# A change to a kernel

A Trainium2 kernel in raw Bass. Each change is traced through the code before it is run; then its result is given, and at the end why.

## The inputs

From the reference program:

~~~python
kernel_name = 'mk_prb_d2_jaxref_r8_0c3c84'
~~~

The reference program's inputs, by name, type and shape:

~~~text
L0_attn_x: float32 [8, 512, 128]
L0_attn_Q: float32 [64, 128, 16]
L0_attn_K: float32 [64, 128, 16]
L0_attn_V: float32 [64, 128, 16]
L0_attn_W: float32 [128, 64, 16]
L0_ffn_router_weight: float32 [32, 128]
L0_ffn_e_score_bias: float32 [32]
L0_ffn_gate_up_proj: float32 [32, 128, 128]
L0_ffn_down_proj: float32 [32, 128, 64]
L0_ffn_shared_gate_w: float32 [128, 128]
L0_ffn_shared_up_w: float32 [128, 128]
L0_ffn_shared_down_w: float32 [128, 128]
L1_attn_norm_w: float32 [128]
L1_attn_Wq: float32 [128, 128]
L1_attn_Wk: float32 [128, 64]
L1_attn_Wv: float32 [128, 64]
L1_attn_Wo: float32 [128, 128]
L1_attn_gate: float32 []
L1_attn_log_temperature: float32 []
L1_ffn_qweights: int32 [6, 128, 128]
L1_ffn_scales: float32 [6, 128, 8]
L1_ffn_biases: float32 [6, 128]
L1_ffn_lora_a: float32 [6, 32, 128]
L1_ffn_lora_b: float32 [6, 128, 32]
L1_ffn_ln_gamma: float32 [3, 128]
L1_ffn_ln_beta: float32 [3, 128]
~~~

## The kernel

This version passes the check below. Parts that the changes do not touch are left out, as marked.

~~~python
from contextlib import ExitStack
import concourse.bass as bass
from concourse import mybir
F32 = mybir.dt.float32
F32R = mybir.dt.float32r
BF16 = mybir.dt.bfloat16
I32 = mybir.dt.int32
U32 = mybir.dt.uint32
ACT = mybir.ActivationFunctionType
ALU = mybir.AluOpType
AX = mybir.AxisListType.X
P = 128
B, T, D = 8, 512, 128
TILES = T // P
H0, DQ = 16, 64
PAIRS = H0 // 2
E, I, TOPK = 32, 64, 6
UNITS = 1 + E // 2
H1, KV1, HD1 = 4, 2, 32
QKV1 = (H1 + 2 * KV1) * HD1
R, GROUP, NLIN = 32, 16, 6
BLOCKS = NLIN // 2
# ... lines 23 to 31 left out
G = 4
ROUNDS0 = B * PAIRS
# ... lines 34 to 43 left out
RROWS = 4
# ... lines 45 to 61 left out
def build(nc, a, out_dram):
    with ExitStack() as ctx:
# ... lines 64 to 67 left out
        x_all = sb("x_all", [P, B, TILES, D])
# ... lines 69 to 87 left out
        lin = sb("lin", [P, NLIN, D])
        bias_col = sb("bias_col", [P, NLIN])
        bias_bf = sb("bias_bf", [P, NLIN, D], BF16)
        bias_on = sb("bias_on", [P, P], BF16)
# ... lines 92 to 114 left out
        rrow = sb("rrow", [P, RROWS, T])
# ... lines 116 to 133 left out
        with ExitStack() as first:
            gu_hi = first.enter_context(nc.sbuf_tensor("gu_hi", [P, UNITS, 2 * P], F32R))
            with ExitStack() as raw:
                gu_raw = raw.enter_context(nc.sbuf_tensor("gu_raw", [P, UNITS, 2 * P], F32))
            gu_lo = first.enter_context(nc.sbuf_tensor("gu_lo", [P, UNITS, 2 * P], F32R))
        room0 = sb("room0", [P, UNITS * 2 * P])
        room1 = sb("room1", [P, UNITS * 2 * P])
# ... lines 141 to 144 left out
        qw = probs[:, 0:NLIN * D].rearrange("p (n d) -> p n d", n=NLIN).bitcast(I32)
        qs, bias_raw = (probs[:, k * NLIN * D:(k + 1) * NLIN * D].rearrange("p (n d) -> p n d", n=NLIN) for k in (1, 2))
        la, lb = (flat_pt[0:R, k * NLIN * D:(k + 1) * NLIN * D].rearrange("p (n d) -> p n d", n=NLIN) for k in (0, 1))
        lora = flat_pt[:, 2 * NLIN * D:3 * NLIN * D]
        room = [v_all[:, :, :].rearrange("p t n -> p (t n)"), room0[:, :], room1[:, :], flat_yt]
        def rows(v):
            return v.rearrange("p (t n) -> p t n", t=TILES)
        xn1 = [rows(room[g][:, 0:T]) for g in range(G)]
        ht = [room[g][:, T:2 * T] for g in range(G)]
        gt = [room[g][:, 2 * T:3 * T] for g in range(G)]
        zn = [rows(room[g][:, 3 * T:4 * T]) for g in range(G)]
        qkv1 = [rows(room[g][:, 4 * T:6 * T]) for g in range(G)]
        kn1 = [rows(room[g][:, 6 * T:7 * T]) for g in range(G)]
        y1t = [room[g][:, 7 * T:8 * T] for g in range(G)]
        QK = (H1 + KV1) * HD1
        sq1 = [rows(room[g][:, 6 * T:6 * T + TILES * QK]) for g in range(G)]
        psum = ctx.enter_context(nc.psum_tensor("psum", [P, 8, 512], F32))
        bank = [psum[:, i, :] for i in range(8)]
        TURN_BANK = [4, 5, 4, 5, 4]
        SUMS = bank[5]
        ACC = bank[7]
        UNIT_BANKS = [bank[0:2], bank[2:4]]
# ... lines 167 to 173 stand in the diff
        gu_loaded = sem("gu_loaded")
        w1_room = sem("w1_room")
        w1_loaded = sem("w1_loaded")
# ... lines 177 to 221 left out
        rrow_ready = sem("rrow_ready")
# ... lines 223 to 226 left out
        y_divided = sem("y_divided")
        y_done = sem("y_done")
        y_ready = sem("y_ready")
        gu_done = sem("gu_done")
        silu_done = sem("silu_done")
        su_done = sem("su_done")
        hm_ready = sem("hm_ready")
        down_done = sem("down_done")
        acc_done = sem("acc_done")
        x1_ready = sem("x1_ready")
        rows_done = sem("rows_done")
        rows_ready = sem("rows_ready")
        x1_var_ready = sem("x1_var_ready")
        x1_rstd_ready = sem("x1_rstd_ready")
        row1_ready, tr1_done, ht_ready, xr_ready = ([sem(f"{n}{g}") for g in range(G)] for n in ("row1_ready", "tr1_done", "ht_ready", "xr_ready"))
        qkv1_done = sem("qkv1_done")
        qkv1_ready = sem("qkv1_ready")
# ... lines 244 to 246 left out
        lin_done = sem("lin_done")
        var1_ready = sem("var1_ready")
# ... lines 249 to 252 left out
        f_done = sem("f_done")
        h_ready = sem("h_ready")
# ... lines 255 to 269 left out
        GROUPS = B // G
# ... lines 271 to 286 left out
        def _(sp):
            def load_x(b):
                sp.dma_start(x_all[:, b, :, :], x_v[b, :, :, :]).then_inc(x_loaded[b], 16)
# ... lines 290 to 315 left out
            def spread_sums0(b, p):
                n = b * PAIRS + p
                if n >= RROWS:
                    sp.wait_ge(y_divided, n - RROWS + 1)
                for h in range(2):
                    sp.dma_start(rrow[h * DQ:(h + 1) * DQ, p % RROWS, :], sums[b, p, h, :].partition_broadcast(DQ)).then_inc(rrow0_loaded[p % RROWS], 16)
            for b in range(B):
# ... lines 323 to 330 left out
                for u in range(2, UNITS):
# ... lines 332 to 335 left out
                    if b == 0:
                        sp.wait_ge(y_done, PAIRS)
                        for dst, src in w1_loads[2 * (u - 2):2 * (u - 1)]:
                            sp.dma_start(dst, src).then_inc(w1_loaded, 16)
            for b in range(B):
                sp.wait_ge(rows_ready, b + 1)
                sp.dma_start(out_v[b, :, :, :], x_all[:, b, :, :]).then_inc(stored, 16)
            sp.wait_ge(stored, 16 * B)
        @block.gpsimd
        def _(pool):
# ... lines 346 to 367 left out
            def spread_sums1(n):
                pool.wait_ge(rinv_ready, ROUNDS0 + 2 * n + 2)
# ... lines 370 to 372 left out
                pool.tensor_copy(spread[:, :, :].rearrange("p t (h m) -> p t h m", h=H1),
                                 heads.unsqueeze(3).to_broadcast([P, TILES, H1, HD1])).then_inc(spread_ready, 1)
            def divide_batch(b):
                for p in range(PAIRS):
                    n = b * PAIRS + p
                    pool.wait_ge(rrow0_loaded[n % RROWS], 32 * (n // RROWS + 1))
                    pool.wait_ge(y_ready, n + 1)
                    pool.tensor_tensor(yt[:, p, :], yt[:, p, :], rrow[:, p % RROWS, :], ALU.mult).then_inc(y_divided, 1)
# ... lines 381 to 386 left out
            def second_layer_weights():
                setup.step(pool.memset(bias_on[:, :], 0.0))
                for part in range(3):
                    setup.step(pool.memset(bias_on[32 * part:32 * part + 1, :], 1.0))
# ... lines 391 to 394 left out
                for part in range(3):
                    rest = slice(32 * part, 32 * part + 32) if part else slice(0, P)
                    for k in range(part):
                        if k:
                            setup.step(pool.tensor_copy(bias_bf[rest, :, :], bias_raw[rest, :, :]))
                        setup.step(pool.tensor_tensor(bias_raw[rest, :, :], bias_raw[rest, :, :], bias_bf[rest, :, :], ALU.subtract))
                    setup.step(pool.tensor_copy(bias_bf[rest, :, :], bias_raw[rest, :, :]))
                setup.step(pool.tensor_copy(lin[:, :, :], qw))
                setup.step(pool.tensor_scalar(lin[:, :, :], lin[:, :, :], 1.0 / 7.5, -1.0, ALU.mult, ALU.add))
                setup.step(pool.tensor_tensor(lin[:, :, :], lin[:, :, :], qs, ALU.mult))
                pool.wait_ge(lora_taken, 2)
                pool.tensor_tensor(lin[:, :, :].rearrange("p i o -> p (i o)"), lin[:, :, :].rearrange("p i o -> p (i o)"), lora,
                                   ALU.add).then_inc(lin_ready, 1)
            def inv_sqrt1(b):
                s = slice(b * TILES, (b + 1) * TILES)
                pool.wait_ge(x1_var_ready, b + 1)
                setup.step(pool.tensor_tensor(rstd[:, s], var[:, s], mhalf[:, s], ALU.pow))
                pool.tensor_tensor(nmr[:, s], nmean[:, s], rstd[:, s], ALU.mult)
                setup.step(pool.tensor_tensor(rsmall[:, 1, s], rstd[:, s], rstd[:, s], ALU.mult))
                setup.step(pool.tensor_tensor(rsmall[:, 1, s], rsmall[:, 1, s], mv[:, s, 1], ALU.mult))
                setup.step(pool.tensor_scalar(rsmall[:, 1, s], rsmall[:, 1, s], EPS_RMS, None, ALU.add))
                pool.tensor_tensor(rsmall[:, 0, s], rsmall[:, 1, s], mhalf[:, s], ALU.pow).then_inc(x1_rstd_ready, 1)
            for b in range(B):
                if b < B - 1:
                    inv_sqrt0(b + 1)
                divide_batch(b)
                if b == 0:
# ... lines 422 to 428 stand in the diff
                    s = slice((n0 + g) * TILES, (n0 + g + 1) * TILES)
                    pool.wait_ge(var1_ready, (q * BLOCKS + k) * G + g + 1)
                    setup.step(pool.tensor_tensor(rstd[:, s], var[:, s], mhalf[:, s], ALU.pow))
                    pool.tensor_tensor(nmr[:, s], nmean[:, s], rstd[:, s], ALU.mult).then_inc(nmr_ready, 1)
                def add_rows1(g):
                    pool.wait_ge(tr1_done[g], q + 1)
                    pool.tensor_tensor(xn1[g], xn1[g], x_all[:, n0 + g, :, :], ALU.add).then_inc(xr_ready[g], 1)
                def inv_norms(g, half):
                    c = slice(half * TILES // 2 * (H1 + KV1), (half + 1) * TILES // 2 * (H1 + KV1))
                    pool.wait_ge(ss1_ready, n0 + g + 1)
                    pool.tensor_tensor(rn1[:, g, c], ss1[:, g, c], mhalf[:, 0:TILES // 2 * (H1 + KV1)], ALU.pow).then_inc(rn1_ready, 1)
                def norm_qk(g):
                    pool.wait_ge(rn1_ready, 2 * (n0 + g) + 2)
                    rn = rn1[:, g, :].rearrange("p (t h) -> p t h", t=TILES)
                    setup.step(pool.tensor_tensor(rn[:, :, 0:H1], rn[:, :, 0:H1], temp1[:, 1:2].unsqueeze(1).to_broadcast([P, TILES, H1]), ALU.mult))
                    qv = qkv1[g][:, :, 0:H1 * HD1].rearrange("p t (h d) -> p t h d", d=HD1)
                    kv = qkv1[g][:, :, H1 * HD1:QK].rearrange("p t (h d) -> p t h d", d=HD1)
                    pool.tensor_tensor(qv, qv, rn[:, :, 0:H1].unsqueeze(3).to_broadcast([P, TILES, H1, HD1]), ALU.mult)
                    kn_v = kn1[g].rearrange("p t (h r d) -> p t h r d", r=H1 // KV1, d=HD1)
                    for r in range(H1 // KV1):
# ... lines 449 to 463 stand in the diff
                add_rows1(0)
# ... lines 465 to 470 stand in the diff
                inv_sqrt(2, 2)
                inv_sqrt(2, 3)
                norm_qk(1)
                for g in range(2, G):
# ... lines 475 to 485 stand in the diff
                act.activation(table_out[:, :], mhalf[:, 0:1], func)
            act.wait_ge(pool_setup, 1)
            load_table(ACT.Exp)
            for i, (ab, pairs) in enumerate(WQKV_PIECES):
                act.wait_ge(wqkv_loaded[i], 16)
                act.activation(wqkv_hi[:, ab, pairs, :], wqkv_raw[:, ab, pairs, :], ACT.Copy).then_inc(wqkv_hi_ready, 1)
                if i == 0:
                    act.wait_ge(router_loaded, 32)
                    act.activation(rw_hi[:, :], rw_raw[:, :], ACT.Copy).then_inc(rw_hi_ready, 1)
                    act.wait_ge(tr_done, 1)
                    act.activation(xt_hi[:, 0, :], bank[4], ACT.Copy).then_inc(xt_hi_ready, 1)
            def split_gu(k):
                u = GU_PIECES[k]
                act.wait_ge(gu_loaded, 16)
                act.activation(gu_hi[:, u, :], gu_raw[:, u, :], ACT.Copy).then_inc(gu_hi_ready, 1)
            def second_layer_weights():
                act.wait_ge(w_loaded, W_LOADS)
                act.activation(wqkv1[:, :], wqkv1[:, :], ACT.Copy, scale=norm_w[:, 0:1])
                act.activation(wo1[:, :], wo1[:, :], ACT.Copy, scale=gate1[:, 0:1]).then_inc(act_setup, 1)
                act.wait_ge(lora_done, 1)
                act.activation(lora[:, 0:512], bank[4], ACT.Copy).then_inc(lora_taken, 1)
                act.activation(lora[:, 512:NLIN * D], bank[5][:, 0:NLIN * D - 512], ACT.Copy).then_inc(lora_taken, 1)
# ... lines 508 to 510 left out
            def copy_xt(b):
                act.wait_ge(tr_done, b + 1)
                act.activation(xt_hi[:, b % 2, :], bank[4], ACT.Copy).then_inc(xt_hi_ready, 1)
# ... lines 514 to 521 left out
            def take_values(b, fills):
                for f in fills:
                    t, half = f // VHALVES, f % VHALVES
                    act.wait_ge(v_done, b * FILLS + f + 1)
                    act.activation(v_all[:, t, half * 512:(half + 1) * 512], bank[4 + f % 2], ACT.Copy).then_inc(v_taken, 1)
            def round_q(n, scale):
                act.wait_ge(qk_done, n * 2 + 1)
                act.activation(qk_hi[:, n % 2, 0, :], qk_banks(n)[0], ACT.Copy, scale=scale).then_inc(qk_hi_ready, 1)
            def round_k(n):
                act.wait_ge(qk_done, n * 2 + 2)
                act.activation(qk_hi[:, n % 2, 1, :], qk_banks(n)[1], ACT.Copy).then_inc(qk_hi_ready, 1)
            def take_tile1(rnd):
                act.wait_ge(turned, turn_count(rnd, 4))
                act.activation(turned_rows(rnd)[:, :, 0:2, 1, :], bank[TURN_BANK[4]].rearrange("p (h j q) -> p h j q", h=2, q=P), ACT.Copy).then_inc(pt4_ready, 1)
            def take_sums1(n):
                act.wait_ge(sums_turned, n + 1)
                act.wait_ge(y_divided, ROUNDS0 + n)
                act.activation(rrow[:, 0, :], SUMS, ACT.Copy).then_inc(rrow_ready, 1)
            def take_sums0(b):
                act.wait_ge(rinv0_turned, b + 1)
                act.activation(rinv0_rows, SUMS[0:PAIRS * 2 * TILES, 0:P], ACT.Copy).then_inc(rinv0_copied, 1)
            def copy_y(n):
                act.wait_ge(y_done, n + 1)
                act.activation(yt[:, n % PAIRS, :], bank[6], ACT.Copy).then_inc(y_ready, 1)
            def silu(n, u):
                act.wait_ge(gu_done, n + 1)
                if u >= 3:
                    act.wait_ge(hm_ready, n // UNITS * (UNITS - 1) + u - 2)
                act.activation(sg[:, u % 2, :], UNIT_BANKS[u % 2][0], ACT.Silu).then_inc(silu_done, 1)
            def copy_combt(b):
                act.wait_ge(combt_done, b + 1)
                act.activation(combt, bank[7][:, 0:P], ACT.Copy).then_inc(combt_ready, 1)
            def first_layer(b):
# ... lines 555 to 558 left out
                for p in range(PAIRS):
# ... lines 560 to 579 left out
                    if b == 0 and p == len(GU_PIECES):
                        act.wait_ge(w_loaded, W_LOADS)
                        act.activation(w_out0[:, :, :], w_out0[:, :, :], ACT.Copy, scale=OUT0).then_inc(act_setup, 1)
                take_tile1(b * PAIRS + PAIRS - 1)
                for u in range(UNITS):
                    silu(b * UNITS + u, u)
                    if b == B - 1 and u == ROWS_AFTER:
                        act.wait_ge(y_done, ROUNDS0)
                        norm_rows1(0, 0)
# ... lines 589 to 591 left out
                    if b < B - 1:
# ... lines 593 to 601 left out
            def norm_rows1(n0, g):
                act.wait_ge(x1_rstd_ready, n0 + g + 1)
                for t in range(TILES):
                    k = (n0 + g) * TILES + t
                    last = act.activation(xn1[g][:, t, :], x_all[:, n0 + g, t, :], ACT.Identity, scale=rstd[:, k:k + 1], bias=nmr[:, k:k + 1])
                last.then_inc(row1_ready[g], 1)
# ... lines 608 to 610 left out
            for b in range(B):
                first_layer(b)
            act.wait_ge(gu_done, B * UNITS)
# ... lines 614 to 624 stand in the diff
                    o = psum[:, 6:8, :].rearrange("p b n -> p (b n)")
                    for t in range(TILES):
                        k = (n0 + g) * TILES + t
                        last = act.activation(qkv1[g][:, t, :], o[:, t * QKV1:(t + 1) * QKV1], ACT.Copy, scale=rsmall[:, 0, k:k + 1])
                    last.then_inc(qkv1_ready, 1)
                def norm(k, g):
                    act.wait_ge(nmr_ready, (q * BLOCKS + k) * G + g + 1)
                    for t in range(TILES):
                        c = (n0 + g) * TILES + t
                        last = act.activation(zn[g][:, t, :], rows(bank[g])[:, t, :], ACT.Identity, scale=rstd[:, c:c + 1], bias=nmr[:, c:c + 1])
                    last.then_inc(zn_ready, 1)
# ... lines 636 to 654 stand in the diff
                take_qkv1(3)
                gelu(1, 0)
                norm(1, 1)
                gelu(1, 1)
                round_q(ROUNDS0 + n0, 1.0)
                norm(1, 2)
                norm(1, 3)
                gelu(1, 2)
                gelu(1, 3)
                round_k(ROUNDS0 + n0)
                norm(2, 0)
                norm(2, 1)
                gelu(2, 0)
                gelu(2, 1)
                norm(2, 2)
                norm(2, 3)
                gelu(2, 2)
                gelu(2, 3)
                load_table(ACT.Exp)
                def copy_y1(g):
                    act.wait_ge(y_done, ROUNDS0 + n0 + g + 1)
                    act.activation(y1t[g], bank[6], ACT.Copy).then_inc(y_ready, 1)
                for r in range(2 * G + 1):
                    n, g, first = ROUNDS0 + n0 * 2 + r, r // 2, r % 2 == 0
                    if r == 0:
                        exps(n, 0)
                    if first and g + 1 < G:
                        round_q(ROUNDS0 + n0 + g + 1, 1.0)
# ... lines 683 to 685 left out
                        exps(n, 0)
                    if first and g + 1 < G:
# ... lines 688 to 705 stand in the diff
            def stats0(b):
                dve.wait_ge(x_loaded[b], 16)
                for t in range(TILES):
                    last = dve.bn_stats(stats[:, b * TILES + t, :], x_all[:, b, t, :])
                chain.step(last)
            def variances0(b):
# ... lines 712 to 715 left out
                dve.tensor_scalar(var[:, s], mv[:, s, 1], EPS, None, ALU.add).then_inc(var_ready, 1)
            def norm_rows(b, dst):
                dve.wait_ge(rstd_ready, b + 1)
                for t in range(TILES):
                    last = dve.tensor_scalar(dst[:, t, :], x_all[:, b, t, :], mv_b[:, b, t, 0:1], rstd_b[:, b, t:t + 1],
                                             ALU.subtract, ALU.mult)
# ... lines 722 to 730 left out
            def over_experts(v):
                return v.unsqueeze(2).to_broadcast([P, TILES, E])
            sm, ri = route_sum[:, 0, :], route_sum[:, 1, :]
            chosen = corr[:, :, 0:E]
            def take_logits(b):
# ... lines 736 to 740 left out
                dve.tensor_tensor(rl[:, :, :], lg, over_experts(sm), ALU.add).then_inc(rl_ready, 1)
# ... lines 742 to 764 left out
            def route_divide():
                chain.step(dve.reciprocal(ri, sm))
                dve.tensor_tensor(comb_et, comb[:, :, :], over_experts(ri), ALU.mult).then_inc(comb_ready, 1)
# ... lines 768 to 782 left out
            def rest_q(n, scale):
                dve.wait_ge(qk_hi_ready, n * 2 + 1)
                dve.scalar_tensor_tensor(qk_lo[:, n % 2, 0, :], qk_banks(n)[0], scale, qk_hi[:, n % 2, 0, :].bitcast(F32),
                                         ALU.mult, ALU.subtract).then_inc(qk_lo_ready, 1)
# ... lines 787 to 800 left out
            def invert_sums(rnd):
                p = rnd % PAIRS
                dst = rinv0[:, p * 2 * TILES:(p + 1) * 2 * TILES]
                if rnd >= ROUNDS0:
                    dst = rinv1[:, rnd % 2 * 2 * TILES:(rnd % 2 + 1) * 2 * TILES]
                    if rnd % 2 == 0 and rnd > ROUNDS0:
                        dve.wait_ge(spread_ready, (rnd - ROUNDS0) // 2)
# ... lines 808 to 821 left out
            def gate(n, u):
                dve.wait_ge(silu_done, n + 1)
                last = dve.tensor_tensor((sg if u else hm)[:, u % 2, :], sg[:, u % 2, :], UNIT_BANKS[u % 2][1], ALU.mult)
                last.then_inc(su_done, 1)
            def hidden(b, u):
                m = b * (UNITS - 1) + u - 1
                dve.wait_ge(su_done, b * UNITS + u + 1)
                dve.wait_ge(crow_loaded[m % CROWS], 32 * (m // CROWS + 1))
                if u >= 2:
                    dve.wait_ge(down_done, b * UNITS + u - 1)
                dve.tensor_tensor(hm[:, u % 2, :], sg[:, u % 2, :], crow[:, m % CROWS, :], ALU.mult).then_inc(hm_ready, 1)
            def add_rows(b):
                dve.wait_ge(acc_done, b + 1)
                x = x_all[:, b, :, :].rearrange("p t d -> p (t d)")
                dve.tensor_tensor(x, x, ACC, ALU.add).then_inc(x1_ready, 1)
# ... lines 837 to 839 left out
            def first_layer(b):
# ... lines 841 to 864 left out
                for u in range(UNITS):
                    if u == 0:
                        take_turned(n, [3, 2])
                    gate(b * UNITS + u, u)
                    if u:
                        hidden(b, u)
                    if b < B - 1:
                        if u == NORM_AFTER:
                            norm_rows(b + 1, xn)
                    if b and u == STATS1_AFTER:
                        row_stats(b - 1, x_all[:, b - 1, :, :], x1_var_ready)
                    if b < B - 1:
# ... lines 877 to 883 left out
            def row_stats(b, src, out_sem):
                s = slice(b * TILES, (b + 1) * TILES)
                for t in range(TILES):
                    last = dve.bn_stats(stats[:, b * TILES + t, :], src[:, t, :])
                chain.step(last)
                for t in range(TILES):
                    last = dve.bn_aggr(mv[:, b * TILES + t, :], stats[:, b * TILES + t, :])
                chain.step(last)
                dve.tensor_scalar(nmean[:, s], mv[:, s, 0], -1.0, None, ALU.mult)
                dve.tensor_scalar(var[:, s], mv[:, s, 1], EPS, None, ALU.add).then_inc(out_sem, 1)
            def norm_rows1(n0, g):
                dve.wait_ge(x1_rstd_ready, n0 + g + 1)
                for t in range(TILES):
                    k = (n0 + g) * TILES + t
                    last = dve.tensor_scalar(xn1[g][:, t, :], x_all[:, n0 + g, t, :], mv[:, k, 0:1], rstd[:, k:k + 1], ALU.subtract, ALU.mult)
# ... lines 899 to 914 stand in the diff
                    chain.step(dve.tensor_reduce(ss1[:, g, :].rearrange("p (t h) -> p t h", t=TILES), sq1[g].rearrange("p t (h d) -> p t h d", d=HD1), AX, ALU.add))
                    dve.tensor_scalar(ss1[:, g, :], ss1[:, g, :], EPS_L2 * EPS_L2, None, ALU.max).then_inc(ss1_ready, 1)
                def add_hidden(k, g):
                    dve.wait_ge(f_done, (q * (BLOCKS - 1) + k) * G + g + 1)
                    dve.scalar_tensor_tensor(ht[g], bank[g], bias_col[:, 2 * k + 1:2 * k + 2], ht[g], ALU.add, ALU.add).then_inc(h_ready, 1)
                def take_ffn(g):
                    dve.wait_ge(ffn_done, n0 + g + 1)
# ... lines 922 to 958 stand in the diff
                row_maxima(ROUNDS0 + n0 * 2, 0)
                take_ffn(2)
                take_ffn(3)
                def add_attention(g, n0=n0):
                    dve.wait_ge(rows_done, n0 + g + 1)
                    dve.tensor_tensor(x_all[:, n0 + g, :, :].rearrange("p t d -> p (t d)"), rows1_bank(g), xn1[g].rearrange("p t d -> p (t d)"),
# ... lines 965 to 971 stand in the diff
                    if 0 < r < 2 * G:
                        row_maxima(n, 0)
                    if r:
                        invert_sums(n - 1)
                    if first and g + 1 < G:
                        rest_q(ROUNDS0 + n0 + g + 1, 1.0)
# ... lines 978 to 980 left out
                        row_maxima(n, 2)
                    if first and g + 1 < G:
# ... lines 983 to 992 stand in the diff
            K = dict(skip_group_check=True)
            def transpose_rows(dst, src):
                for t in range(TILES):
                    last = nc.tensor.transpose(dst[:, t * P:(t + 1) * P], src[:, t, :], ident[:, :])
                return last
            pe.wait_ge(ident_ready, 1)
            def add_lora():
                pe.wait_ge(w1_loaded, W1_LOADS)
                o = psum[:, 4:6, :].rearrange("p b n -> p (b n)")
                for i in range(NLIN):
                    last = mm(o[:, i * D:(i + 1) * D], la[:, i, :], lb[:, i, :], start=True, stop=True)
# ... lines 1004 to 1021 left out
            def score_chunk(rnd, c, buf, head_rows, later, hide):
                hi, lo = qk_hi[:, buf, :, :], qk_lo[:, buf, :, :]
                k = head_rows[0].stop - head_rows[0].start
                for i, t in enumerate(CHUNKS[c]):
                    w, o = P * (t + 1), SCORE_COL[t]
                    qs_, ks = slice(t * P, (t + 1) * P), slice(0, w)
                    for n, (ql, kl) in enumerate(((hi, hi), (hi, lo), (lo, hi))):
                        for h, r in enumerate(head_rows):
                            mm(bank[SCORE_BANK[c] + h][:, o:o + w], ql[r, 0, qs_], kl[r, 1, ks], start=i == 0 and n == 0, stop=False, **K)
# ... lines 1031 to 1037 left out
            def turn_step(rnd, s):
# ... lines 1039 to 1041 left out
                if s == 1 and rnd > ROUNDS0:
                    pe.wait_ge(rrow_ready, (rnd - ROUNDS0) // 2)
# ... lines 1044 to 1056 left out
            def turn_sums1(n):
                pe.wait_ge(spread_ready, n + 1)
                pe.wait_ge(pt_ready, (ROUNDS0 + 2 * n + 2) * (TURNS - 1) - 1)
# ... lines 1060 to 1064 left out
            def weigh_values(Y, rnd, heads, m):
                pe.wait_ge(pt4_ready, rnd + 1)
                pe.wait_ge(pt_ready, (rnd + 1) * (TURNS - 1))
                for k in range(TILES):
                    first = max(k, 1)
# ... lines 1070 to 1076 left out
                last.then_inc(y_done, 1)
# ... lines 1078 to 1081 left out
            def project_unit(b, u):
                n = b * UNITS + u
                if u >= 2:
                    pe.wait_ge(su_done, n - 1)
# ... lines 1086 to 1091 left out
            def unit_down(b, u):
                if u:
                    pe.wait_ge(hm_ready, b * (UNITS - 1) + u)
                else:
                    pe.wait_ge(su_done, b * UNITS + 1)
                    pe.wait_ge(combt_ready, b + 1)
                    if b:
                        pe.wait_ge(x1_ready, b)
# ... lines 1100 to 1102 left out
            def project_out(t):
                for p in range(PAIRS):
                    last = mm(ACC[:, t * P:(t + 1) * P], yt[:, p, t * P:(t + 1) * P], w_out0[:, p, :], start=False, stop=(p == PAIRS - 1), **K)
                return last
# ... lines 1107 to 1124 left out
            def first_chunks(b):
                n = b * PAIRS
                pe.wait_ge(qk_lo_ready, n * 2 + 2)
                if b:
                    pe.wait_ge(su_done, b * UNITS)
                score0(n, 0)
            def slot(n, head):
                p = n % PAIRS
                if p == 0:
# ... lines 1134 to 1136 left out
                    if n:
                        pe.wait_ge(x1_ready, n // PAIRS)
# ... lines 1139 to 1144 left out
                if p < PAIRS - 1:
                    pe.wait_ge(y_ready, n - 1) if p > 1 else pe.wait_ge(qk_lo_ready, n * 2 + 1)
# ... lines 1147 to 1160 left out
                pe.wait_ge(qk_lo_ready, (n + 1) * 2 + 1) if p < PAIRS - 1 else pe.wait_ge(y_ready, n - 1)
                weigh_pair(n - 1)
            def first_head(b):
                if b:
                    pe.wait_ge(y_divided, b * PAIRS)
# ... lines 1166 to 1174 left out
                if b:
                    project_out(3).then_inc(acc_done, 1)
            def units(b):
# ... lines 1178 to 1185 left out
                pe.wait_ge(y_ready, n)
                weigh_pair(n)
                turn_sums0(b)
                for u in range(2, UNITS):
                    project_unit(b, u)
                    if b < B - 1:
# ... lines 1192 to 1195 left out
                        if u == QK_AFTER:
                            pe.wait_ge(y_ready, n + 1)
# ... lines 1198 to 1216 left out
            for b in range(B):
                if b == 1:
                    pe.wait_ge(act_setup, 1)
                for p in range(PAIRS):
                    slot(b * PAIRS + p, lambda: first_head(b))
                if b == 0:
# ... lines 1223 to 1236 stand in the diff
                    pe.wait_ge(qkn_ready, n0 + g + 1)
                    transpose_rows(bank[6], qkv1[g][:, :, 0:H1 * HD1]).then_inc(qk_done, 1)
                def turn_k(g):
                    transpose_rows(bank[7], kn1[g]).then_inc(qk_done, 1)
                def weigh_batch(g):
# ... lines 1242 to 1250 stand in the diff
                        pe.wait_ge(qkv1_ready, n0 + g)
# ... lines 1252 to 1278 stand in the diff
                    if k < BLOCKS - 1:
                        mm(bank[g], lin[:, 2 * k + 1, :], gt[g], start=True, stop=True).then_inc(f_done, 1)
                        return
                    mm(bank[g], bias_on[0:96, :], bias_bf[0:96, NLIN - 1, :].unsqueeze(1).to_broadcast([96, TILES, D]), start=True, stop=False, **K)
                    for t in range(TILES):
                        c = slice(t * P, (t + 1) * P)
# ... lines 1285 to 1332 stand in the diff
                turn_norm(2, 2)
                turn_norm(2, 3)
                def output_rows(g, n0=n0):
                    pe.wait_ge(rrow_ready, n0 + g + 1)
                    pe.wait_ge(y_divided, ROUNDS0 + n0 + g + 1)
                    for t in range(TILES):
# ... lines 1339 to 1346 stand in the diff
                pe.wait_ge(qk_lo_ready, (ROUNDS0 + n0) * 2 + 2)
                for g in range(2):
                    pe.wait_ge(ffn_ready, n0 + g + 1)
                score1(0, 0)
                lin_out(2, 2)
                lin_out(2, 3)
                for r in range(2 * G + 1):
                    n, g, first = ROUNDS0 + n0 * 2 + r, r // 2, r % 2 == 0
                    if r:
# ... lines 1356 to 1362 stand in the diff
                        pe.wait_ge(exp_done, exp_count(n - 1, 2))
                        score1(r, 0)
                    if r:
                        turn_step(n - 1, 4)
                    if first and 0 < g < G - 1:
# ... lines 1368 to 1373 stand in the diff
                    if r == 0:
                        pe.wait_ge(ffn_ready, n0 + G)
                    if r < 2 * G:
                        score1(r, 1)
                    if r == 0:
                        turn_q(1)
                        turn_k(1)
# ... lines 1381 to 1394 stand in the diff
    from concourse import mybir as _mybir
    from concourse.bass_utils import run_bass_kernel_spmd as _run
    g = {k: _np.asarray(v) for k, v in inputs.items()}
    def heads_first(w):
        return w.transpose(1, 2, 0).reshape(D, H0 * DQ)
    gu = g["L0_ffn_gate_up_proj"].reshape(E // 2, 2, 2, I, D)
    gu = gu.transpose(4, 0, 2, 1, 3).reshape(D, E // 2, 2 * P)
    shared = _np.concatenate([g["L0_ffn_shared_gate_w"], g["L0_ffn_shared_up_w"]], 0).T.reshape(D, 1, 2 * P)
    dn = g["L0_ffn_down_proj"].transpose(0, 2, 1).reshape(E // 2, P, D).transpose(1, 0, 2)
    shared_dn = g["L0_ffn_shared_down_w"].T.reshape(P, 1, D)
    lay = {
        "x": g["L0_attn_x"],
        "wqkv": _np.concatenate([heads_first(g[f"L0_attn_{n}"]) for n in "QKV"], 1),
        "w_out0": g["L0_attn_W"].transpose(2, 1, 0).reshape(PAIRS, P, D).transpose(1, 0, 2),
# ... lines 1409 to 1413 left out
        "norm_w": g["L1_attn_norm_w"].reshape(D, 1),
# ... lines 1415 to 1436 left out
~~~

## The check

Each version is built for the chip and then run in the instruction-level simulator with its race detector on. The run must end, and the outputs must be finite and agree with the reference within bounds. A version can fail by a data race, a semaphore race, a deadlock, NaN or inf, wrong values, a read of memory that it has not written, or a refusal by the build. The simulator fills memory that was never written with NaN and refuses most reads of bytes that still belong to an earlier tile.

## Change 1, to the kernel above

~~~diff
--- before.py
+++ after.py
@@ -167,7 +167,9 @@
         def qk_banks(n):
             return (bank[4], bank[5]) if n < ROUNDS0 and n % PAIRS == 0 else (bank[6], bank[7])
         def rows1_bank(g):
-            return bank[4] if g == G - 1 else bank[7]
+            return bank[3] if g == G - 1 else bank[7]
+        def copied1(n):
+            return ROUNDS0 + n - n // G
         x_loaded = [sem(f"x_loaded{i}") for i in range(B)]
         wqkv_loaded = [sem(f"wqkv_loaded{i}") for i in range(3)]
         router_loaded = sem("router_loaded")
@@ -422,7 +424,6 @@
                     second_layer_weights()
                 else:
                     inv_sqrt1(b - 1)
-            inv_sqrt1(B - 1)
             for q in range(GROUPS):
                 n0 = q * G
                 def inv_sqrt(k, g):
@@ -449,15 +450,14 @@
                         last = pool.tensor_tensor(kn_v[:, :, :, r, :], kv,
                                                   rn[:, :, H1:H1 + KV1].unsqueeze(3).to_broadcast([P, TILES, KV1, HD1]), ALU.mult)
                     last.then_inc(qkn_ready, 1)
-                add_rows1(1)
-                add_rows1(2)
                 inv_sqrt(0, 0)
                 inv_sqrt(0, 1)
                 inv_sqrt(0, 2)
+                add_rows1(1)
                 inv_norms(0, 0)
+                inv_norms(0, 1)
                 inv_sqrt(0, 3)
-                inv_norms(0, 1)
-                add_rows1(3)
+                add_rows1(2)
                 inv_sqrt(1, 0)
                 norm_qk(0)
                 inv_sqrt(1, 1)
@@ -465,6 +465,7 @@
                 inv_sqrt(1, 2)
                 inv_sqrt(1, 3)
                 inv_norms(1, 0)
+                add_rows1(3)
                 inv_sqrt(2, 0)
                 inv_sqrt(2, 1)
                 inv_norms(1, 1)
@@ -475,11 +476,14 @@
                     inv_norms(g, 0)
                     inv_norms(g, 1)
                     norm_qk(g)
+                if q == 0:
+                    inv_sqrt1(B - 1)
                 for g in range(G):
                     spread_sums1(n0 + g)
-                    pool.wait_ge(rrow_ready, n0 + g + 1)
-                    pool.wait_ge(y_ready, ROUNDS0 + n0 + g + 1)
-                    pool.tensor_tensor(y1t[g], y1t[g], rrow[:, 0, :], ALU.mult).then_inc(y_divided, 1)
+                    if g < G - 1:
+                        pool.wait_ge(rrow_ready, n0 + g + 1)
+                        pool.wait_ge(y_ready, copied1(n0 + g + 1))
+                        pool.tensor_tensor(y1t[g], y1t[g], rrow[:, 0, :], ALU.mult).then_inc(y_divided, 1)
         @block.scalar
         def _(act):
             def load_table(func):
@@ -614,11 +618,13 @@
             norm_rows1(0, 1)
             norm_rows1(0, 2)
             load_table(ACT.Gelu)
+            def take_ht(q, g):
+                act.wait_ge(tr1_done[g], q + 1)
+                act.activation(ht[g], bank[g], ACT.Copy).then_inc(ht_ready[g], 1)
+            take_ht(0, 0)
+            take_ht(0, 1)
             for q in range(GROUPS):
                 n0 = q * G
-                def take_ht(g):
-                    act.wait_ge(tr1_done[g], q + 1)
-                    act.activation(ht[g], bank[g], ACT.Copy).then_inc(ht_ready[g], 1)
                 def take_qkv1(g):
                     act.wait_ge(qkv1_done, n0 + g + 1)
                     act.wait_ge(x1_rstd_ready, n0 + g + 1)
@@ -636,19 +642,17 @@
                 def gelu(k, g):
                     act.wait_ge(znt_done, (q * BLOCKS + k) * G + g + 1)
                     act.activation(gt[g], bank[4 + g % 2], ACT.Gelu, scale=ln_g[:, k:k + 1], bias=ln_b[:, k:k + 1]).then_inc(gt_ready, 1)
-                take_ht(0)
-                take_ht(2)
-                take_ht(1)
-                take_qkv1(0)
                 norm(0, 0)
-                take_ht(3)
+                take_ht(q, 2)
                 norm(0, 1)
                 gelu(0, 0)
+                take_qkv1(0)
                 norm(0, 2)
                 gelu(0, 1)
+                take_ht(q, 3)
+                gelu(0, 2)
                 take_qkv1(1)
                 norm(0, 3)
-                gelu(0, 2)
                 take_qkv1(2)
                 gelu(0, 3)
                 norm(1, 0)
@@ -688,18 +692,18 @@
                         round_k(ROUNDS0 + n0 + g + 1)
                     if r < 2 * G:
                         exps(n, 2)
+                    if r == 2 * G:
+                        load_table(ACT.Gelu)
+                        if q + 1 < GROUPS:
+                            take_ht(q + 1, 0)
                     if first and g:
                         take_sums1(n0 + g - 1)
-                        copy_y1(g - 1)
+                        if g < G:
+                            copy_y1(g - 1)
                     if r < 2 * G:
                         exps(n, 1)
-                    if q + 1 < GROUPS and r >= 2 * G - 1:
-                        act.wait_ge(rows_ready, n0 + r - 2 * G + 2)
-                        norm_rows1(n0 + G, r - 2 * G + 1)
                 if q + 1 < GROUPS:
-                    act.wait_ge(rows_ready, n0 + G - 1)
-                    norm_rows1(n0 + G, G - 2)
-                load_table(ACT.Gelu)
+                    take_ht(q + 1, 1)
         @block.vector
         def _(dve):
             chain = Chain(dve, dve_chain, 0)
@@ -899,16 +903,15 @@
                 last.then_inc(row1_ready[g], 1)
             for b in range(B):
                 first_layer(b)
-            dve.wait_ge(acc_done, B)
+            def stats1(q, k, g):
+                dve.wait_ge(lin_done, (q * BLOCKS + k) * G + g + 1)
+                row_stats(q * G + g, rows(bank[g]), var1_ready)
+            for g in range(G - 1):
+                stats1(0, 0, g)
+            add_rows(B - 1)
             norm_rows1(0, G - 1)
-            add_rows(B - 1)
-            dve.wait_ge(x1_ready, B)
-            row_stats(B - 1, x_all[:, B - 1, :, :], x1_var_ready)
             for q in range(GROUPS):
                 n0 = q * G
-                def stats1(k, g):
-                    dve.wait_ge(lin_done, (q * BLOCKS + k) * G + g + 1)
-                    row_stats(n0 + g, rows(bank[g]), var1_ready)
                 def square_qk(g):
                     dve.wait_ge(qkv1_ready, n0 + g + 1)
                     chain.step(dve.tensor_tensor(sq1[g], qkv1[g][:, :, 0:QK], qkv1[g][:, :, 0:QK], ALU.mult))
@@ -922,37 +925,28 @@
                     dve.wait_ge(xr_ready[g], q + 1)
                     x = xn1[g].rearrange("p t d -> p (t d)")
                     dve.tensor_tensor(x, x, bank[g], ALU.add).then_inc(ffn_ready, 1)
-                if q:
-                    dve.wait_ge(x1_var_ready, B)
-                stats1(0, 0)
-                if q:
-                    last_rows()
-                    dve.wait_ge(rows_ready, n0)
-                    norm_rows1(n0, G - 1)
-                stats1(0, 1)
-                stats1(0, 2)
+                add_hidden(0, 0)
                 square_qk(0)
-                stats1(0, 3)
-                add_hidden(0, 0)
                 add_hidden(0, 1)
+                stats1(q, 0, 3)
+                stats1(q, 1, 0)
                 square_qk(1)
-                stats1(1, 0)
-                stats1(1, 1)
                 add_hidden(0, 2)
+                stats1(q, 1, 1)
                 square_qk(2)
                 add_hidden(0, 3)
-                stats1(1, 2)
-                stats1(1, 3)
+                stats1(q, 1, 2)
+                stats1(q, 1, 3)
                 add_hidden(1, 0)
                 add_hidden(1, 1)
-                stats1(2, 0)
+                stats1(q, 2, 0)
                 rest_q(ROUNDS0 + n0, 1.0)
-                stats1(2, 1)
+                stats1(q, 2, 1)
                 add_hidden(1, 2)
                 rest_k(ROUNDS0 + n0)
                 add_hidden(1, 3)
-                stats1(2, 2)
-                stats1(2, 3)
+                stats1(q, 2, 2)
+                stats1(q, 2, 3)
                 square_qk(3)
                 take_ffn(0)
                 take_ffn(1)
@@ -965,7 +959,7 @@
                                       ALU.add).then_inc(rows_ready, 1)
                 for r in range(2 * G + 1):
                     n, g, first = ROUNDS0 + n0 * 2 + r, r // 2, r % 2 == 0
-                    if first and g > 1:
+                    if first and 1 < g < G:
                         add_attention(g - 2)
                     if r:
                         take_turned(n - 1, range(0, 2))
@@ -983,10 +977,28 @@
                         rest_k(ROUNDS0 + n0 + g + 1)
                     if r < 2 * G:
                         row_maxima(n, 1)
-                def last_rows(add=add_attention):
-                    add(G - 1)
-                if q == GROUPS - 1:
-                    last_rows()
+                    if q == 0 and r == 2:
+                        dve.wait_ge(x1_ready, B)
+                        row_stats(B - 1, x_all[:, B - 1, :, :], x1_var_ready)
+                    if q + 1 < GROUPS and r == 2 * G - 1:
+                        dve.wait_ge(rows_ready, n0 + 2)
+                        for k in range(2):
+                            norm_rows1(n0 + G, k)
+                add_attention(G - 2)
+                if q + 1 < GROUPS:
+                    dve.wait_ge(rows_ready, n0 + G - 1)
+                    norm_rows1(n0 + G, G - 2)
+                    stats1(q + 1, 0, 0)
+                dve.wait_ge(y_done, ROUNDS0 + n0 + G)
+                dve.wait_ge(rrow_ready, n0 + G)
+                dve.tensor_tensor(y1t[G - 1], bank[6], rrow[:, 0, :], ALU.mult).then_inc(y_divided, 1)
+                if q + 1 < GROUPS:
+                    stats1(q + 1, 0, 1)
+                add_attention(G - 1)
+                if q + 1 < GROUPS:
+                    dve.wait_ge(rows_ready, n0 + G)
+                    norm_rows1(n0 + G, G - 1)
+                    stats1(q + 1, 0, 2)
         @block.tensor
         def _(pe):
             mm = nc.tensor.matmul
@@ -1223,14 +1235,34 @@
                     pe.wait_ge(gu_lo_ready, len(GU_PIECES))
                     pe.wait_ge(w_loaded, W_LOADS)
                 units(b)
+            def turn_rows(q, g):
+                pe.wait_ge(row1_ready[g], q + 1)
+                transpose_rows(bank[g], xn1[g]).then_inc(tr1_done[g], 1)
+            def lin_in(q, k, g):
+                if k:
+                    pe.wait_ge(h_ready, (q * (BLOCKS - 1) + k - 1) * G + g + 1)
+                else:
+                    pe.wait_ge(ht_ready[g], q + 1)
+                mm(bank[g], bias_on[0:96, :], bias_bf[0:96, 2 * k, :].unsqueeze(1).to_broadcast([96, TILES, D]), start=True, stop=False, **K)
+                for t in range(TILES):
+                    last = mm(bank[g][:, t * P:(t + 1) * P], ht[g][:, t * P:(t + 1) * P], lin[:, 2 * k, :], start=False, stop=True, **K)
+                last.then_inc(lin_done, 1)
             unit_down(B - 1, UNITS - 2)
+            pe.wait_ge(su_done, B * UNITS)
+            turn_rows(0, 0)
             unit_down(B - 1, UNITS - 1)
             pe.wait_ge(y_divided, ROUNDS0)
-            for t in range(TILES):
-                last = project_out(t)
-            last.then_inc(acc_done, 1)
             pe.wait_ge(lin_ready, 1)
             pe.wait_ge(act_setup, 3)
+            project_out(0)
+            turn_rows(0, 1)
+            lin_in(0, 0, 0)
+            project_out(1)
+            turn_rows(0, 2)
+            lin_in(0, 0, 1)
+            project_out(2)
+            lin_in(0, 0, 2)
+            project_out(3).then_inc(acc_done, 1)
             for q in range(GROUPS):
                 n0 = q * G
                 def turn_q(g):
@@ -1242,9 +1274,6 @@
                     v1 = (H1 + KV1) * HD1
                     weigh_values(bank[6], ROUNDS0 + (n0 + g) * 2 + 1,
                                  [((pt, pt1)[j][:, h, :, :, :], lambda k, c=v1 + j * HD1: qkv1[g][:, k, c:c + HD1]) for j in range(2) for h in range(2)], HD1)
-                def turn_rows(g):
-                    pe.wait_ge(row1_ready[g], q + 1)
-                    transpose_rows(bank[g], xn1[g]).then_inc(tr1_done[g], 1)
                 def project_qkv(g):
                     pe.wait_ge(ht_ready[g], q + 1)
                     if g:
@@ -1252,27 +1281,21 @@
                     elif q == 0:
                         pe.wait_ge(y_ready, ROUNDS0)
                         pe.wait_ge(x1_ready, B)
+                    else:
+                        pe.wait_ge(y_divided, ROUNDS0 + n0)
+                        pe.wait_ge(rows_ready, n0 - 1)
                     o = psum[:, 6:8, :].rearrange("p b n -> p (b n)")
                     for t in range(TILES):
                         last = mm(o[:, t * QKV1:(t + 1) * QKV1], ht[g][:, t * P:(t + 1) * P], wqkv1[:, :], start=True, stop=True)
                     last.then_inc(qkv1_done, 1)
-                def lin_in(k, g):
-                    if k:
-                        pe.wait_ge(h_ready, (q * (BLOCKS - 1) + k - 1) * G + g + 1)
-                    else:
-                        pe.wait_ge(ht_ready[g], q + 1)
-                    mm(bank[g], bias_on[0:96, :], bias_bf[0:96, 2 * k, :].unsqueeze(1).to_broadcast([96, TILES, D]), start=True, stop=False, **K)
-                    for t in range(TILES):
-                        last = mm(bank[g][:, t * P:(t + 1) * P], ht[g][:, t * P:(t + 1) * P], lin[:, 2 * k, :], start=False, stop=True, **K)
-                    last.then_inc(lin_done, 1)
                 def turn_norm(k, g):
                     pe.wait_ge(zn_ready, (q * BLOCKS + k) * G + g + 1)
                     if g > 1:
                         pe.wait_ge(gt_ready, (q * BLOCKS + k) * G + g - 1)
                     elif k:
                         pe.wait_ge(gt_ready, (q * BLOCKS + k - 1) * G + g + 3)
-                    elif q:
-                        pe.wait_ge(rows_ready, n0)
+                    elif q and g:
+                        pe.wait_ge(rrow_ready, n0)
                     transpose_rows(bank[4 + g % 2], zn[g]).then_inc(znt_done, 1)
                 def lin_out(k, g):
                     pe.wait_ge(gt_ready, (q * BLOCKS + k) * G + g + 1)
@@ -1285,48 +1308,40 @@
                         mm(bank[g][:, c], ht[g][:, c], ident[:, :], start=False, stop=False, **K)
                         last = mm(bank[g][:, c], gt[g][:, c], lin[:, NLIN - 1, :], start=False, stop=True, **K)
                     last.then_inc(ffn_done, 1)
-                turn_rows(0)
-                turn_rows(2)
-                turn_rows(1)
-                lin_in(0, 0)
-                if q:
-                    last_rows()
+                turn_norm(0, 0)
                 project_qkv(0)
-                lin_in(0, 1)
-                turn_rows(3)
-                lin_in(0, 2)
-                project_qkv(1)
-                turn_norm(0, 0)
-                lin_in(0, 3)
                 turn_norm(0, 1)
                 lin_out(0, 0)
+                turn_rows(q, 3)
                 turn_norm(0, 2)
                 lin_out(0, 1)
-                lin_in(1, 0)
+                lin_in(q, 0, 3)
+                project_qkv(1)
+                lin_in(q, 1, 0)
+                lin_out(0, 2)
+                turn_norm(0, 3)
+                lin_in(q, 1, 1)
                 project_qkv(2)
-                turn_norm(0, 3)
-                lin_in(1, 1)
-                lin_out(0, 2)
+                lin_out(0, 3)
                 project_qkv(3)
-                lin_out(0, 3)
                 turn_norm(1, 0)
-                lin_in(1, 2)
+                lin_in(q, 1, 2)
                 pe.wait_ge(qkv1_ready, n0 + G)
                 turn_q(0)
-                lin_in(1, 3)
+                lin_in(q, 1, 3)
                 turn_norm(1, 1)
                 lin_out(1, 0)
                 lin_out(1, 1)
-                lin_in(2, 0)
+                lin_in(q, 2, 0)
                 turn_norm(1, 2)
-                lin_in(2, 1)
+                lin_in(q, 2, 1)
                 turn_norm(1, 3)
                 turn_k(0)
                 lin_out(1, 2)
                 lin_out(1, 3)
-                lin_in(2, 2)
+                lin_in(q, 2, 2)
                 turn_norm(2, 0)
-                lin_in(2, 3)
+                lin_in(q, 2, 3)
                 turn_norm(2, 1)
                 lin_out(2, 0)
                 lin_out(2, 1)
@@ -1339,8 +1354,6 @@
                         c = slice(t * P, (t + 1) * P)
                         last = mm(rows1_bank(g)[:, c], y1t[g][:, c], wo1[:, :], start=True, stop=True)
                     last.then_inc(rows_done, 1)
-                def last_rows(out=output_rows):
-                    out(G - 1)
                 def score1(r, c):
                     head_rows = [slice((2 * (r % 2) + h) * HD1, (2 * (r % 2) + h + 1) * HD1) for h in range(2)]
                     score_chunk(ROUNDS0 + n0 * 2 + r, c, (n0 + r // 2) % 2, head_rows, later1, hide1)
@@ -1356,7 +1369,7 @@
                         turn_step(n - 1, 0)
                         turn_step(n - 1, 1)
                     if first and 0 < g < G - 1:
-                        pe.wait_ge(y_ready, ROUNDS0 + n0 + g - 1)
+                        pe.wait_ge(y_ready, copied1(n0 + g - 1))
                         turn_q(g + 1)
                     if 0 < r < 2 * G:
                         pe.wait_ge(qk_lo_ready, (ROUNDS0 + n0 + g) * 2 + 2)
@@ -1368,6 +1381,8 @@
                         if g > 1:
                             pe.wait_ge(rows_ready, n0 + g - 1)
                         turn_k(g + 1)
+                    if r == 2 * G and q + 1 < GROUPS:
+                        turn_rows(q + 1, 0)
                     if r:
                         turn_step(n - 1, 3)
                         turn_step(n - 1, 2)
@@ -1381,14 +1396,23 @@
                     if r < 2 * G:
                         pe.wait_ge(exp_done, exp_count(n, 0))
                         score1(r, 2)
+                    if r == 2 * G and q + 1 < GROUPS:
+                        turn_rows(q + 1, 1)
                     if first and g:
                         turn_sums1(n0 + g - 1)
                         if g + 1 < G:
                             pe.wait_ge(qk_lo_ready, (ROUNDS0 + n0 + g + 1) * 2 + 1)
+                        if r == 2 * G and q + 1 < GROUPS:
+                            lin_in(q + 1, 0, 0)
                         weigh_batch(g - 1)
                     if not first and g:
                         output_rows(g - 1)
-            last_rows()
+                if q + 1 < GROUPS:
+                    turn_rows(q + 1, 2)
+                    lin_in(q + 1, 0, 1)
+                output_rows(G - 1)
+                if q + 1 < GROUPS:
+                    lin_in(q + 1, 0, 2)
 def kernel(**inputs):
     import numpy as _np
     import concourse.bacc as _bacc
~~~

### Trace

1. Hunks in order.
   - `rows1_bank(3)` moves from bank 4 to bank 3. `copied1` is new and counts `y_ready` at three per group.
   - Pool: `inv_sqrt1(B - 1)` moves behind `norm_qk` in q=0; `add_rows1` and `inv_norms` are reordered; the fourth `y1t` product leaves Pool.
   - Scalar: `take_ht` takes q, is hoisted for (0,0) and (0,1), and is issued at r=8 for the next group; `copy_y1(3)` and the q=1 `norm_rows1` go.
   - Vector: `stats1` is hoisted and runs ahead of `add_rows(B - 1)`; `row_stats(B - 1)` moves to r=2; `y1t[3]` is multiplied out of bank 6; rows of the next group are normalised here.
   - Tensor: `turn_rows` and `lin_in` are hoisted and interleaved with `project_out`; new waits stand in `project_qkv` and `turn_norm`; the `lin_out` / `project_qkv` order changes; the r=8 work overlaps the next group.

2. `y_ready` counts. copied1(1)=65 and copied1(3)=67; in q=1 copied1(5)=68 and copied1(7)=70. Copies number three per group, so the fourth copy overall belongs to n=4, giving 68. The counts agree.

3. `y_divided` now has two incrementers, Pool for g=0..2 and Vector for g=3. Can Vector's come first? It waits `rrow_ready, n0 + G`, and `take_sums1(n0+3)` carries `act.wait_ge(y_divided, ROUNDS0 + n)`, that is 67 in q=0. Pool's three therefore precede it. The next group's first Pool increment needs `rrow_ready` 5, behind `y_divided` 68. Ordered.

4. Does moving `inv_sqrt1(B - 1)` block Pool for good? It waits `x1_var_ready` 8 from Vector at the end of r=2. Tensor's r=2 issues `score1(2,1)` before `turn_sums1(0)`, the first wait on `spread_ready`, so nothing printed makes Vector's r=2 need Pool's spread. No cycle appears.

5. Start of layer 1. `turn_rows(0,0)` writes bank 0 after `su_done, B * UNITS`, so the last gate has read banks 0 and 1. `xn1[3]` lies in `flat_yt`, which `project_out` reads; `norm_rows1(0, G - 1)` now follows `add_rows(B - 1)` and its `acc_done` 8, issued by `project_out(3)`. `lin_in(0,0,2)` needs `ht_ready[2]` from Scalar after `norm(0,0)`, which needs `stats1(0,0,0)` and `inv_sqrt(0,0)`; both need only `lin_in(0,0,0)`. It proceeds.

6. Banks 6 and 7 at q=1: `project_qkv(0)` waits `y_divided` 68 (Vector has read bank 6) and `rows_ready` 3 (`add_attention(2)` has read bank 7). Bank 3 is rewritten by `turn_rows(1,3)` after `row1_ready[3]`, issued behind `add_attention(3)` on Vector. These close. Bank 0 at r=8 depends on exps waits in lines left out.

7. Who reads `ht[g]` around the reordered projections? `project_qkv(g)` reads it as stationary operand: `mm(o[...], ht[g][:, t * P:(t + 1) * P], wqkv1[:, :], ...)`. `add_hidden(0, g)` overwrites it: `dve.scalar_tensor_tensor(ht[g], bank[g], ..., ht[g], ALU.add, ALU.add)`. Its only wait is `f_done`, `(q * (BLOCKS - 1) + k) * G + g + 1`, raised by `lin_out(0, g)`.
   Before the change Tensor issued `project_qkv(g)` ahead of `lin_out(0, g)` for every g. The Trainium skill's TensorE page says matmuls start and complete in program order, so `f_done` then implied that the projection had read `ht[g]`.

8. The new Tensor order is: `turn_norm(0,0)`, `project_qkv(0)`, `turn_norm(0,1)`, `lin_out(0,0)`, `turn_rows(q,3)`, `turn_norm(0,2)`, `lin_out(0,1)`, `lin_in(q,0,3)`, `project_qkv(1)`, `lin_in(q,1,0)`, `lin_out(0,2)`, `turn_norm(0,3)`, `lin_in(q,1,1)`, `project_qkv(2)`, `lin_out(0,3)`, `project_qkv(3)`.
   - g=0 remains projection first.
   - g=1: `lin_out(0,1)` raises `f_done` to 2 while `project_qkv(1)` still lies behind `lin_in(q,0,3)`, which waits `ht_ready[3]`.
   - g=2 and g=3 are likewise reversed.

9. Does another wait on Vector cover g=1? Its order is `add_hidden(0,0)`, `square_qk(0)`, `add_hidden(0,1)`. `square_qk(0)` waits `qkv1_ready` 1, which follows the projection of g=0 only. Tensor's `project_qkv(1)` waits `ht_ready[1]` and `qkv1_ready` 1; neither comes after `add_hidden(0,1)`. So the Vector write of `ht[1]` and the Tensor read have no order either way.
   For g=2, `square_qk(1)` ahead of `add_hidden(0,2)` proves only the projection of g=1. For g=3, `square_qk(2)` proves only g=2. All three pairs are open, in both groups.

10. If the write lands first, the q, k and v rows come from the hidden state after block 0 instead of the normalised rows, so values would also be wrong. Nothing hangs here: each wait in the list is met by earlier work.

11. Weighing: the `ht[1]` pair is unordered on every schedule and is met first, in q=0. Wrong values could accompany it, but the race detector is expected to report the unordered SBUF read and write. The forecast is a data race on `ht[1]` between `add_hidden(0, 1)` and `project_qkv(1)`.

Verdict before the run: it fails with a data race (chance of passing: 4 in 100).

### Result

The version failed with a data race.

~~~text
RaceCondition: Single-core race (core 0)
WRITE(room0) without proper synchronization with prior op READ(room0) which is PE instruction #6877, but this WRITE is only synchronized with PE instructions through #6871.
Prior Instruction I-15623 :  PE Matmult wait:S[qkv1_ready]>=1 out=[dt.float32@psum_set+3072:[[4096, 128], [1, 256]]] in=[dt.float32@wqkv1_set:[[256, 128], [1, 256]], dt.float32@room0_set+512:[[4352, 128], [1, 128]]] start_tensor_calc=True stop_tensor_calc=True tile_size=(128, 128) tile_position=(0, 0) 
Current Instruction I-6467 : DVE TensorScalarPtr wait:S[f_done]>=2 out=[dt.float32@room0_set+512:[[4352, 128], [1, 512]]] in=[dt.float32@psum_set+512:[[4096, 128], [1, 512]], dt.float32@bias_col_set+1:[[6, 128], [1, 1]], dt.float32@room0_set+512:[[4352, 128], [1, 512]]] op0=AluOpType.add reverse0=False op1=AluOpType.add reverse1=False apply_transpose=False is_tensor_scalar_addr=False is_scalar_tensor_tensor=True is_tensor_tensor_scan=False negate_second_output=False  update:S[h_ready]++1
~~~

## Trying a fix

Steps 7 to 9 found this fault. `I-6467`, waiting `f_done` 2, is `add_hidden(0, 1)` writing `ht[1]` in `room0`; `I-15623`, waiting `qkv1_ready` 1, begins `project_qkv(1)`, PE #6877, beyond the covered #6871. `qkv1_done` must guard all three reversed pairs.

~~~diff
--- before.py
+++ after.py
@@ -919,4 +919,6 @@
                     dve.tensor_scalar(ss1[:, g, :], ss1[:, g, :], EPS_L2 * EPS_L2, None, ALU.max).then_inc(ss1_ready, 1)
                 def add_hidden(k, g):
+                    if k == 0:
+                        dve.wait_ge(qkv1_done, n0 + g + 1)
                     dve.wait_ge(f_done, (q * (BLOCKS - 1) + k) * G + g + 1)
                     dve.scalar_tensor_tensor(ht[g], bank[g], bias_col[:, 2 * k + 1:2 * k + 2], ht[g], ALU.add, ALU.add).then_inc(h_ready, 1)
~~~

`qkv1_done` at `n0 + g + 1` comes from the last matmul of `project_qkv(g)`, so all its reads of `ht[g]` precede the write. The new risk is a cycle: `project_qkv(1)` needs `h_ready` from none; `project_qkv(2)` needs `add_hidden(0, 0)` and `add_hidden(0, 1)`, both earlier on Vector; `project_qkv(3)` needs no more. No cycle appears. A hidden race on bank 0 at r=8, resting on left-out lines, remains possible. Chance of passing: 82 in 100.

The patched version passed the check.

The passing run confirms the missing order; it was not run on a chip. The patch cures the fault for g=1 to 3 and keeps the new Tensor order. For g=0 the wait adds nothing. Vector gives up starting those additions before the projections finish. "`qkv1_done` must guard" is too strong: issuing each `project_qkv(g)` before `lin_out(0, g)` would also do. The bank 0 risk was a guess at left-out lines.

## Why change 1 failed

The rule is that an overwrite by another engine may start only behind a wait that is met, directly or through other engines, after the last read of the old data has finished. That the old code kept it follows from its waits and the TensorE page of the Trainium skill: before the change, program order on Tensor made `f_done` cover the projection.

On a chip. The code would be exposed too: the skill's architecture overview calls unsynchronised access by two engines to the same memory a real hazard, and here early writes would corrupt the q, k and v rows. Not run.

The trace in hindsight. The forecast was right. Steps 7 to 9 decided it, and they hold.

Step 5 is loose on one point: the last `gate` reads only bank 1, while bank 0 was read by the `silu` whose `silu_done` that gate waits for, so its conclusion stands. The further pairs of step 9, g=2 and g=3, are not named by the message; the patched version guards them with the same wait, so the runs do not show them separately.

Step 6 left bank 0 at r=8 open on omitted `exps` waits. The patched version keeps that part of change 1, and its run raised no complaint there in the simulator, nor a hang over the moved `inv_sqrt1(B - 1)` of step 4. It settles neither for a chip.

To carry over. When matmuls are reordered on Tensor, list every overwrite of their SBUF operands by another engine, and check that a wait ahead of it is met, directly or through other engines, only after the last read has finished. The semaphore of the matmul that produces the overwrite's input serves for this only if that matmul is issued no earlier than the last read.
